# A change to a kernel

A Trainium2 kernel in raw Bass. Each change is traced through the code before it is run; then its result is given, and at the end why.

## The inputs

The reference program's inputs, by name, type and shape:

~~~text
x: float32 [50000, 128]
src: int32 [50000]
dst: int32 [50000]
L0_gnn_coeffs_t: float32 [3]
L0_gnn_lin_weight: float32 [3, 128, 128]
L0_gnn_lin_bias: float32 [3, 128]
L0_gnn_att_src: float32 [3, 1, 4, 32]
L0_gnn_att_dst: float32 [3, 1, 4, 32]
L1_gnn_W1: float32 [256, 128]
L1_gnn_b1: float32 [128]
L1_gnn_W2: float32 [128, 1]
L1_gnn_b2: float32 [1]
L1_gnn_Wl: float32 [128, 128]
L1_gnn_bl: float32 [128]
~~~

## The kernel

This version passes the check below. Parts that the changes do not touch are left out, as marked.

~~~python
import concourse.bass as bass
from concourse import mybir
from contextlib import ExitStack
F32 = mybir.dt.float32
I32 = mybir.dt.int32
ALU = mybir.AluOpType
ACT = mybir.ActivationFunctionType
AX = mybir.AxisListType
P = 128
N = 50000
E = 50000
D = 128
HEADS = 4
CH = D // HEADS
SLICES = 3
EPS = 1e-5
SLOPE = 0.2
BIG = 1e38
EC = 14
T = 2 * EC * -(-E // (P * 2 * EC))
ECHUNKS = T // EC
SLOTS = EC + 1
PAD_DST = P * T - 1
SKIP = 1 << 17
LAST_FULL = (P - 1) * T
REST = E - LAST_FULL
NC = 10
NB = 5
NB_OUT = 7
NCHUNKS = N // (P * NC)
TAIL = N - NCHUNKS * P * NC
NGROUP = 3
NGROUPS = -(-NC // NGROUP)
assert ECHUNKS % 2 == 0 and NGROUPS == 4
assert 0 < T - NCHUNKS * NC <= NGROUP
assert ((NCHUNKS - 2) // NB * NB + 2 + NB) * NC <= T + 2 * EC
XT = D + HEADS
XD = D + HEADS
HW = D + 2
PAIR = 2 * HW
AGG = D + 2
RADIX = max(P, T)
def wait_past(eng, sem, value):
    if isinstance(value, int) and value <= 0:
        return
    eng.wait_ge(sem, value)
def wait_apart(eng, past, sem, value):
    wait_past(eng, sem, value)
    if not isinstance(value, int):
        eng.sem_inc(past, 1)
class Chunk:
    def __init__(self, c, buf, turn, parts=P, tiles=NC):
        self.c, self.buf, self.turn, self.parts, self.tiles = c, buf, turn, parts, tiles
    def rows(self, table, cols):
        if self.parts == P:
            part = table[bass.ds(self.c * (P * NC), P * NC), cols]
        else:
            part = table[NCHUNKS * P * NC:N, cols]
        return part.rearrange("(p j) f -> p j f", p=self.parts)
# ... lines 60 to 65 left out
def node_chunks(eng, body, lead, buffers):
# ... lines 67 to 76 left out
    for c in range(buffers * turns, NCHUNKS + 1):
        body(*(at(c + i) for i in range(lead + 1)))
def edge_chunks(eng, body):
    body(0, 0, 0)
    body(1, 1, 0)
    with eng.Fori(1, ECHUNKS // 2) as k:
        body(2 * k, 0, k)
        body(2 * k + 1, 1, k)
class Mem:
    def __init__(self, nc, ctx, sem_ctx=None):
        self.nc, self.ctx, self.sem_ctx, self.taken = nc, ctx, sem_ctx or ctx, []
    def sb(self, name, shape, dt=F32):
        return self.ctx.enter_context(self.nc.sbuf_tensor(name, shape, dt))
    def ps(self, name, banks=1):
        return self.ctx.enter_context(self.nc.psum_tensor(name, [P, 512 * banks], F32))
    def sem(self, name):
        self.taken.append(self.sem_ctx.enter_context(self.nc.semaphore(name)))
        return self.taken[-1]
    def sems(self, name, n):
        return [self.sem(f"{name}{i}") for i in range(n)]
class Const:
    def __init__(self, m):
        self.ident = m.sb("ident", [P, P])
        self.ones = m.sb("ones", [P, P])
        self.before = m.sb("before", [P, P])
        self.upto = m.sb("upto", [P, P])
        self.proj = m.sb("proj", [P, D + 2 * HEADS])
        self.proj_bias = m.sb("proj_bias", [P, D + 2 * HEADS])
        self.w1_src = m.sb("w1_src", [P, D])
        self.w1_dst = m.sb("w1_dst", [P, D])
        self.b1 = m.sb("b1", [P, D])
        self.w2 = m.sb("w2", [P, D])
        self.b2 = m.sb("b2", [P, 1])
        self.wl = m.sb("wl", [P, D])
        self.bl = m.sb("bl", [P, D])
        self.eps = m.sb("eps", [P, 1])
        self.pool_past = m.sem("pool_past")
        self.sp_past = m.sem("sp_past")
        self.trash = m.sb("trash", [P, 1])
class Edges:
    def __init__(self, m):
        self.src = m.sb("e_src", [P, T + 2 * EC], I32)
        self.dst = m.sb("e_dst", [P, T], I32)
        self.dst_pick = m.sb("e_dst_pick", [P, T + 2 * EC], I32)
        self.put = m.sb("e_put", [P, T], I32)
        self.dst_f = m.sb("e_dst_f", [P, T])
        self.reset = m.sb("e_reset", [P, T])
        self.last = m.sb("e_last", [P, T])
        self.head_end = m.sb("e_head_end", [P, T])
        self.go_on_rev = m.sb("e_go_on_rev", [P, T])
        self.key_rev = m.sb("e_key_rev", [P, T + 2 * EC])
        self.pick_rev = m.sb("e_pick_rev", [P, T + 2 * EC], I32)
def constants(nc, m, k, coeffs, lin_weight, lin_bias, att_src, att_dst, w1, b1, w2, b2, wl, bl):
    w_all = m.sb("w_all", [P, SLICES, D])
    col_all = m.sb("col_all", [P, 3, SLICES])
    mix = m.sb("mix", [P, SLICES])
    w_mix = m.sb("w_mix", [P, D])
    cols = m.sb("cols", [P, 3])
# ... lines 135 to 141 left out
    with nc.Block() as block:
        @block.sync
        def _(sp):
            loads = [
                (w_all[:, :, :], lin_weight.rearrange("b o i -> o b i")),
                (col_all[:, 0, :], lin_bias.rearrange("b o -> o b")),
                (col_all[:, 1, :], att_src.rearrange("b q h c -> (q h c) b")),
                (col_all[:, 2, :], att_dst.rearrange("b q h c -> (q h c) b")),
                (mix[:, :], coeffs.unsqueeze(0).to_broadcast([P, SLICES])),
                (k.w1_src[:, :], w1[0:D, :]),
                (k.w1_dst[:, :], w1[D:2 * D, :]),
                (k.b1[:, :], b1.unsqueeze(0).to_broadcast([P, D])),
                (k.w2[:, :], w2.rearrange("d one -> one d").to_broadcast([P, D])),
                (k.b2[:, :], b2.unsqueeze(0).to_broadcast([P, 1])),
                (k.wl[:, :], wl[:, :]),
                (k.bl[:, :], bl.unsqueeze(0).to_broadcast([P, D])),
            ]
            with nc.allow_non_contiguous_dma(reason="small weights, once"):
                for to, of in loads:
                    sp.dma_start(to, of).then_inc(loaded, 16)
            wait_apart(sp, k.sp_past, loaded, 16 * len(loads))
            sp.sem_inc(kept, 1)
        @block.gpsimd
        def _(pool):
            wait_apart(pool, k.pool_past, filled, 1)
            nc.gpsimd.affine_select(out=k.ident[:, :], in_=k.ones[:, :], pattern=[[-1, P]], compare_op=ALU.is_equal,
                                    fill=0.0, base=0, channel_multiplier=1).then_inc(drawn, 1)
            nc.gpsimd.affine_select(out=k.before[:, :], in_=k.ones[:, :], pattern=[[1, P]], compare_op=ALU.is_gt,
                                    fill=0.0, base=0, channel_multiplier=-1).then_inc(drawn, 1)
            nc.gpsimd.affine_select(out=k.upto[:, :], in_=k.ones[:, :], pattern=[[-1, P]], compare_op=ALU.is_ge,
                                    fill=0.0, base=0, channel_multiplier=1).then_inc(drawn, 1)
            nc.gpsimd.iota(k.trash[:, :], pattern=[[0, 1]], base=N, channel_multiplier=1,
                           allow_small_or_imprecise_dtypes=True).then_inc(drawn, 1)
            wait_apart(pool, k.pool_past, drawn, 4)
        @block.vector
        def _(v):
            v.memset(k.ones[:, :], 1.0).then_inc(filled, 1)
            v.memset(k.eps[:, :], EPS)
            v.memset(eye_att[:, :], 0.0).then_inc(spread, 1)
            v.wait_ge(kept, 1)
            v.tensor_scalar(w_mix[:, :], w_all[:, 0, :], mix[:, 0:1], None, op0=ALU.mult).then_inc(mixed, 1)
            v.tensor_scalar(cols[:, :], col_all[:, :, 0], mix[:, 0:1], None, op0=ALU.mult).then_inc(mixed, 1)
            for b in range(1, SLICES):
                v.wait_ge(mixed, 2 * b)
                v.scalar_tensor_tensor(out=w_mix[:, :], in0=w_all[:, b, :], scalar=mix[:, b:b + 1], in1=w_mix[:, :],
                                       op0=ALU.mult, op1=ALU.add).then_inc(mixed, 1)
                v.scalar_tensor_tensor(out=cols[:, :], in0=col_all[:, :, b], scalar=mix[:, b:b + 1], in1=cols[:, :],
                                       op0=ALU.mult, op1=ALU.add).then_inc(mixed, 1)
            v.wait_ge(mixed, 2 * SLICES)
            v.wait_ge(spread, 1)
            v.wait_ge(drawn, 1)
            for h in range(HEADS):
                rows = slice(CH * h, CH * h + CH)
                v.tensor_copy(eye_att[rows, D + h:D + h + 1], cols[rows, 1:2])
                v.tensor_copy(eye_att[rows, D + HEADS + h:D + HEADS + h + 1], cols[rows, 2:3])
            v.tensor_copy(eye_att[:, 0:D], k.ident[:, :])
            v.tensor_scalar(bias_wide[:, :], k.ones[:, :], cols[:, 0:1], None, op0=ALU.mult).then_inc(spread, 1)
            v.wait_ge(folded, 2)
            v.tensor_copy(k.proj[:, :], ps_w[:, 0:D + 2 * HEADS])
            v.tensor_copy(k.proj_bias[:, :], ps_b[:, 0:D + 2 * HEADS]).then_inc(kept, 1)
            v.wait_ge(kept, 2)
        @block.tensor
        def _(pe):
            pe.wait_ge(spread, 2)
            pe.matmul(ps_w[:, 0:D + 2 * HEADS], w_mix[:, :], eye_att[:, :], start=True, stop=True).then_inc(folded, 1)
            pe.matmul(ps_b[:, 0:D + 2 * HEADS], bias_wide[:, :], eye_att[:, :], start=True, stop=True).then_inc(folded, 1)
def edges_in(nc, m, k, e, src, dst, flag):
    prev = m.sb("prev", [P, T], I32)
# ... lines 210 to 214 left out
    with nc.Block() as block:
        @block.sync
        def _(sp):
            wait_apart(sp, k.sp_past, blank, 1)
            loads = [
                (e.src[0:P - 1, 0:T], src[0:LAST_FULL].rearrange("(p t) -> p t", t=T)),
                (e.src[P - 1:P, 0:REST], src[LAST_FULL:E].unsqueeze(0)),
                (e.dst[0:P - 1, :], dst[0:LAST_FULL].rearrange("(p t) -> p t", t=T)),
                (e.dst[P - 1:P, 0:REST], dst[LAST_FULL:E].unsqueeze(0)),
                (prev[0:1, 1:T], dst[0:T - 1].unsqueeze(0)),
                (prev[1:P - 1, :], dst[T - 1:LAST_FULL - 1].rearrange("(p t) -> p t", t=T)),
                (prev[P - 1:P, 0:REST + 1], dst[LAST_FULL - 1:E].unsqueeze(0)),
            ]
            for to, of in loads:
                sp.dma_start(to, of).then_inc(loaded, 16)
            wait_apart(sp, k.sp_past, loaded, 16 * len(loads))
        @block.vector
        def _(v):
            v.memset(e.src[:, :], 0)
            v.memset(e.dst[:, :], PAD_DST)
            v.memset(prev[:, :], 0).then_inc(blank, 1)
            v.wait_ge(loaded, 16 * 7)
            v.tensor_copy(e.dst_f[:, :], e.dst[:, :])
            v.tensor_copy(prev_f[:, :], prev[:, :]).then_inc(step, 1)
            v.wait_ge(step, 1)
            v.tensor_tensor(falls[:, :], prev_f[:, :], e.dst_f[:, :], op=ALU.is_gt).then_inc(step, 1)
            v.wait_ge(step, 2)
            v.tensor_reduce(fall[:, :], falls[:, :], AX.X, ALU.max).then_inc(step, 1)
            v.wait_ge(counted, 1)
            v.tensor_copy(flag[:, :], ps_f[0:1, 0:1]).then_inc(step, 1)
            v.wait_ge(step, 4)
        @block.tensor
        def _(pe):
            pe.wait_ge(step, 3)
            pe.matmul(ps_f[0:1, 0:1], fall[:, :], k.ones[:, 0:1], start=True, stop=True).then_inc(counted, 1)
def edges_sorted(nc, m, k, e, flag, by_low, by_dst):
    pairs = m.sb("pairs", [P, T, 2], I32)
# ... lines 252 to 268 left out
    with nc.Block() as block:
        @block.gpsimd
        def _(pool):
            nc.gpsimd.iota(number_i[:, :], pattern=[[1, RADIX]], base=0, channel_multiplier=0).then_inc(numbered, 1)
            with pool.If(pool.value_load(flag[0:1, 0:1], min_val=0, max_val=P) != 0):
                for n, radix, table in passes:
                    with pool.Fori(0, T) as t:
                        wait_apart(pool, k.pool_past, ready, n * T + t + 1)
                        pool.indirect_dma_start(table[:, :], bass.IndirectOffsetOnAxis(at_i[:, 0:1], 0), pair[:, :],
                                                None).then_inc(sent, 16)
                        wait_apart(pool, k.pool_past, sent, 16 * (n * T + t + 1))
                        pool.sem_inc(taken, 1)
        @block.sync
        def _(sp):
            with sp.If(sp.value_load(flag[0:1, 0:1], min_val=0, max_val=P) != 0):
                for n, radix, table in passes:
                    wait_apart(sp, k.sp_past, taken, (n + 1) * T)
                    sp.dma_start(pairs[:, :, :], table.rearrange("(p t) two -> p t two", t=T)).then_inc(back, 16)
                    wait_apart(sp, k.sp_past, back, 16 * (n + 1))
        @block.tensor
        def _(pe):
            with pe.If(pe.value_load(flag[0:1, 0:1], min_val=0, max_val=P) != 0):
                for n, radix, table in passes:
                    pe.wait_ge(counted, n + 1)
                    pe.matmul(ps_c[:, 0:radix], k.ones[:, :], count[:, 0:radix], start=True, stop=True)
                    pe.matmul(ps_e[:, 0:radix], k.before[:, :], count[:, 0:radix], start=True,
                              stop=True).then_inc(summed, 1)
        @block.vector
        def _(v):
            with v.If(v.value_load(flag[0:1, 0:1], min_val=0, max_val=P) != 0):
# ... lines 299 to 307 left out
                for n, radix, table in passes:
# ... lines 309 to 330 left out
                    with v.Fori(0, T) as t:
# ... lines 332 to 338 left out
                        v.tensor_copy(at_i[:, :], at[:, :])
                        v.tensor_copy(pair[:, :], pairs[:, bass.ds(t, 1), :].rearrange("p one two -> p (one two)")).then_inc(ready, 1)
                        v.wait_ge(taken, n * T + t + 1)
                    done[0] += 2 * T
                v.wait_ge(back, 16 * len(passes))
                v.tensor_copy(e.src[:, 0:T], pairs[:, :, 0])
                v.tensor_copy(e.dst[:, :], pairs[:, :, 1]).then_inc(placed, 1)
                v.wait_ge(placed, 1)
def k_ones(k, n):
# ... lines 348 to 404 left out
NORM_STEPS = 3
def nodes_in(nc, m, k, e, x, by_src, by_dst, pairs, spent):
    src_rows = [m.sb(f"src_rows{i}", [P, NC, XT]) for i in range(NB)]
    pair_rows = [m.sb(f"pair_rows{i}", [P, NC, PAIR]) for i in range(NB)]
# ... lines 409 to 421 left out
    x_in = m.sems("in_x_landed", NB)
# ... lines 423 to 438 left out
    with nc.Block() as block:
        @block.sync
        def _(sp):
            def body(now, _1, _2, _3, coming):
                if coming:
                    wait_apart(sp, k.sp_past, stored[coming.buf], 48 * coming.turn)
                    sp.dma_start(pair_rows[coming.buf][0:coming.parts, 0:coming.tiles, 0:D],
                                 coming.rows(x, slice(0, D))).then_inc(x_in[coming.buf], 16)
                if now:
                    part = (slice(0, now.parts), slice(0, now.tiles))
                    wait_apart(sp, k.sp_past, mul_kept, now.c * NGROUPS + now.groups())
                    for table, rows, width in ((by_src, src_rows, XT), (pairs, pair_rows, PAIR)):
                        sp.dma_start(now.rows(table, slice(0, width)), rows[now.buf][part]).then_inc(stored[now.buf], 16)
                    wait_apart(sp, k.sp_past, e_kept, now.c + 1)
                    sp.dma_start(by_dst[:, bass.ds(now.c * NC, columns(now)), :],
                                 dst_rows[now.buf][:, 0:columns(now), :]).then_inc(stored[now.buf], 16)
            for sem in spent:
                sp.sem_clear(sem)
            node_chunks(sp, body, lead=4, buffers=NB)
            for h in range(NB):
                wait_apart(sp, k.sp_past, stored[h], 48 * uses(h, NB))
        @block.gpsimd
        def _(pool):
            def body(_0, _1, _2, _3, coming):
                if coming:
                    wait_apart(pool, k.pool_past, indexed, coming.c + 1)
                    wait_apart(pool, k.pool_past, stored[coming.buf], 48 * coming.turn)
                    for j in range(columns(coming)):
                        pool.indirect_dma_start(dst_rows[coming.buf][:, j, 0:D], None, x[:, :],
                                                bass.IndirectOffsetOnAxis(dst_at[coming.buf][:, j:j + 1], 0)
                                                ).then_inc(e_in[coming.buf], 16)
            node_chunks(pool, body, lead=4, buffers=NB)
        @block.vector
        def _(v):
            def indices(c, buf):
                v.tensor_copy(dst_at[buf][:, :], e.dst_pick[:, bass.ds(c * NC, NC)]).then_inc(indexed, 1)
            def statistics(ch):
                b, cols, s = ch.buf, columns(ch), small[ch.buf]
                v.wait_ge(x_in[b], 16 * (ch.turn + 1))
                norm_stats(v, lambda j: pair_rows[b][0:ch.parts, j, 0:D], stats[b], ch.parts, range(ch.tiles))
                v.wait_ge(e_in[b], 16 * NC * ch.turn + 16 * cols)
                for j in range(cols):
                    ins = v.bn_stats(stats[b][:, NC + j, :], dst_rows[b][:, j, 0:D])
# ... lines 482 to 635 left out
def attention(nc, m, k, e, by_src, by_dst, pairs, h_rev, sums, joint):
    TG = 4
    tgroups = [(j, min(TG, EC - j)) for j in range(0, EC, TG)]
    NT = len(tgroups)
# ... lines 640 to 669 left out
    W_AT, R_AT = 0, HEADS * SLOTS
# ... lines 671 to 685 left out
    PICKS = 16 * EC
    PUTS = 16 * EC
    STEPS = 14
    with nc.Block() as block:
        @block.gpsimd
        def _(pool):
            def pick(c, b, turn):
                wait_apart(pool, k.pool_past, ready, c + 1)
                for j in range(EC):
                    pool.indirect_dma_start(src_rows[b][:, j, :], None, by_src[:, :],
                                            bass.IndirectOffsetOnAxis(src_at[b][:, j:j + 1], 0)).then_inc(picked[b], 16)
            def put_rows(c, b):
                for j in range(EC):
                    if j % TG == 0:
                        wait_apart(pool, k.pool_past, rows_done, NT * c + j // TG + 1)
                    pool.indirect_dma_start(pairs[:, :], bass.IndirectOffsetOnAxis(put_at[b][:, j:j + 1], 0),
                                            out_rows[b][:, j, :], None, bounds_check=N - 1,
                                            oob_is_err=False).then_inc(put[b], 16)
            pick(0, 0, 0)
            with pool.Fori(0, ECHUNKS // 2 - 1) as t:
                pick(2 * t + 1, 1, t)
                put_rows(2 * t, 0)
                pick(2 * t + 2, 0, t + 1)
                put_rows(2 * t + 1, 1)
            pick(ECHUNKS - 1, 1, ECHUNKS // 2 - 1)
            put_rows(ECHUNKS - 2, 0)
            put_rows(ECHUNKS - 1, 1)
            for b in range(2):
                wait_apart(pool, k.pool_past, put[b], PUTS * (ECHUNKS // 2))
        @block.sync
        def _(sp):
            wait_apart(sp, k.sp_past, set_up, 1)
            def chunk(c, b, turn):
                wait_apart(sp, k.sp_past, ready, c + 1)
                sp.dma_start(dst_rows[b][:, :, :], by_dst[:, bass.ds(c * EC, EC), :]).then_inc(streamed[b], 16)
                if not (isinstance(c, int) and c == 0):
                    store_h(c - 1, 1 - b)
                wait_apart(sp, k.sp_past, picked[b], PICKS * (turn + 1))
                sp.dma_start(sums[bass.ds(c * (P * EC), P * EC), :].rearrange("(p j) f -> p (j f)", p=P),
                             zeros[:, :]).then_inc(zeroed, 16)
            def store_h(c, b):
                wait_apart(sp, k.sp_past, norm_done, NT * (c + 1))
                sp.dma_start(h_rev[:, bass.ds((ECHUNKS - 1 - c) * EC, EC), :], h_rows[b][:, :, :]).then_inc(h_out[b], 16)
            edge_chunks(sp, chunk)
            store_h(ECHUNKS - 1, 1)
            sp.dma_start(sums[P * T:P * T + P, :], zeros[:, 0:AGG]).then_inc(zeroed, 16)
            wait_apart(sp, k.sp_past, zeroed, 16 * (ECHUNKS + 1))
            for b in range(2):
                wait_apart(sp, k.sp_past, h_out[b], 16 * (ECHUNKS // 2))
        @block.vector
        def _(v):
            def indices(c, b):
                v.tensor_copy(src_at[b][:, :], e.src[:, bass.ds(c * EC, EC)]).then_inc(ready, 1)
            for b in range(2):
                indices(b, b)
# ... lines 741 to 749 left out
            v.wait_ge(set_up, 1)
            def chunk(c, b, turn):
                cols = bass.ds(c * EC, EC)
                base = c * STEPS
# ... lines 754 to 833 left out
                v.tensor_tensor(head[:, D:D + 2 * HEADS], head[:, D:D + 2 * HEADS],
                                few_sum[:, :, :].rearrange("p two h -> p (two h)"), op=ALU.add).then_inc(step, 1)
                for g, (j, n) in enumerate(tgroups):
                    v.wait_ge(mul_done, NT * c + g + 1)
# ... lines 838 to 845 left out
        def _(act):
            def chunk(c, b, turn):
                act.wait_ge(gaps, c + 1)
                act.activation(fade[:, :, 1:SLOTS], gap[:, 0, :, :], ACT.Exp).then_inc(fade_done, 1)
                act.activation(weight[:, :, 1:SLOTS], gap[:, 1, :, :], ACT.Exp).then_inc(weight_done, 1)
                act.wait_ge(fade_done, c + 1)
                act.activation(fades.rearrange("p (h f) j -> p h f j", h=HEADS),
                               fade[:, :, :].unsqueeze(2).to_broadcast([P, HEADS, CH, SLOTS]), ACT.Copy).then_inc(spread, 1)
                act.wait_ge(varied, c + 1)
                act.activation(small[:, 5, :], small[:, 4, :], ACT.Sqrt, bias=k.eps[:, :]).then_inc(rooted, 1)
                act.wait_ge(scaled, c + 1)
                if not (isinstance(turn, int) and turn == 0):
                    act.wait_ge(h_out[b], 16 * turn)
                wait_past(act, turn_done, NT * (c - 1))
                for j0, n in tgroups:
                    for j in range(j0, j0 + n):
                        ins = act.activation(h_rows[b][:, EC - 1 - j, :], out_rows[b][:, j, 0:D], ACT.Relu,
                                             bias=small[:, 7, j:j + 1], scale=small[:, 6, j:j + 1])
                    ins.then_inc(norm_done, 1)
                for g, (j, n) in enumerate(tgroups):
                    act.wait_ge(turn_done, NT * c + g + 1)
                    wait_past(act, mul_done, NT * c + g - 1)
                    act.activation(turned[g % 2][:, 0:n, :], ps_t[:, 0:n * P].rearrange("p (j f) -> p j f", j=n),
                                   ACT.Copy).then_inc(turn_kept, 1)
            edge_chunks(act, chunk)
        @block.tensor
        def _(pe):
            def chunk(c, b, turn):
                def turn_over(g):
                    j, n = tgroups[g]
                    pe.wait_ge(norm_done, NT * c + g + 1)
                    wait_past(pe, turn_kept, NT * c + g)
                    for i in range(n):
                        ins = pe.transpose(ps_t[:, i * P:(i + 1) * P], h_rows[b][:, EC - 1 - (j + i), :], k.ident[:, :])
                    ins.then_inc(turn_done, 1)
                turn_over(0)
                for g, (j, n) in enumerate(tgroups):
                    if g + 1 < NT:
                        turn_over(g + 1)
                    pe.wait_ge(turn_kept, NT * c + g + 1)
                    wait_past(pe, rows_done, NT * c + g - 1)
                    for i in range(n):
                        ins = pe.matmul(ps_p[g % 2][:, i * D:(i + 1) * D], turned[g % 2][:, i, :], k.w1_src[:, :], start=True, stop=True)
                    ins.then_inc(mul_done, 1)
            edge_chunks(pe, chunk)
def joints(nc, m, k, e, x, pairs, h_rev, joint):
    W = D + HEADS
# ... lines 893 to 903 left out
    rows = [m.sb(f"j_rows{i}", [P, PAIR]) for i in range(2)]
# ... lines 905 to 925 left out
    with nc.Block() as block:
        @block.vector
        def _(v):
# ... lines 929 to 981 left out
            for i in range(2):
# ... lines 983 to 988 left out
                link(v.tensor_tensor(rows[i][:, 0:D], rows[i][:, 0:D], xrow[i][:, 0:D], op=ALU.add))
            norm_stats(v, lambda j: rows[j][:, 0:D], stats, P, range(2)).then_inc(normed_, 1)
            norm_moments(v, stats, small, normed_, 0, P, 2)
            link(v.scalar_tensor_tensor(out=small[:, 4, :], in0=small[:, 3, :], scalar=0.25, in1=small[:, 2, :],
# ... lines 993 to 1010 left out
        def _(act):
            act.wait_ge(stage, 1)
            act.activation(fac[:, :, :], fac[:, :, :], ACT.Exp).then_inc(weighed, 1)
            act.wait_ge(stage, 3)
            act.activation(small[:, 5, :], small[:, 4, :], ACT.Sqrt, bias=k.eps[:, :]).then_inc(acts, 1)
            act.wait_ge(stage, 4)
            for i in range(2):
                act.activation(h[i][:, :], rows[i][:, 0:D], ACT.Relu, bias=small[:, 7, i:i + 1],
                               scale=small[:, 6, i:i + 1]).then_inc(h_kept, 1)
        @block.tensor
        def _(pe):
            pe.wait_ge(keyed, 1)
            for i in range(2):
                ins = pe.transpose(ps_k[:, i * P:(i + 1) * P], key[:, i:i + 1].to_broadcast([P, P]), k.ident[:, :])
            ins.then_inc(turned, 1)
            for hd in range(HEADS):
                for i in range(2):
                    ins = pe.transpose(ps_m[:, (2 * hd + i) * P:(2 * hd + i + 1) * P],
                                       part[i][:, D + hd:D + hd + 1].to_broadcast([P, P]), k.ident[:, :])
            ins.then_inc(peaks, 1)
            pe.wait_ge(masked, 1)
            pe.wait_ge(stage, 2)
            for i in range(2):
                for j in range(2):
                    ins = pe.matmul(ps_s[:, i * W:(i + 1) * W], same[j][:, i, :], scaled[:, j, :], start=(j == 0), stop=(j == 1))
            ins.then_inc(summed, 1)
            for i in range(2):
                pe.wait_ge(h_kept, 2)
                pe.transpose(ps_h[:, i * P:(i + 1) * P], h[i][:, :], k.ident[:, :]).then_inc(muls, 1)
            pe.wait_ge(stage, 5)
            for i in range(2):
                pe.matmul(ps_h[:, 256 + i * D:256 + (i + 1) * D], hT[i][:, :], k.w1_src[:, :], start=True, stop=True).then_inc(muls, 1)
        @block.gpsimd
        def _(pool):
            wait_apart(pool, k.pool_past, indexed, 1)
            for i in range(2):
                pool.indirect_dma_start(xrow[i][:, :], None, x[:, :],
                                        bass.IndirectOffsetOnAxis(key_at[i][:, 0:1], 0)).then_inc(gathered, 16)
            wait_apart(pool, k.pool_past, ready, 1)
            for i in range(2):
                pool.indirect_dma_start(pairs[:, :], bass.IndirectOffsetOnAxis(put[i][:, 0:1], 0), rows[i][:, :], None,
                                        bounds_check=N - 1, oob_is_err=False).then_inc(out, 16)
            pool.indirect_dma_start(h_rev.rearrange("p t f -> (p t) f"), bass.IndirectOffsetOnAxis(h_put[:, 0:1], 0),
                                    h[1][:, :], None, bounds_check=P * T - 1, oob_is_err=False).then_inc(out, 16)
            wait_apart(pool, k.pool_past, out, 48)
        @block.sync
        def _(sp):
            wait_apart(sp, k.sp_past, h_kept, 2)
            sp.dma_start(h_rev[:, 0:1, :].rearrange("p one f -> p (one f)"), h[0][:, :]).then_inc(tails_out, 16)
            wait_apart(sp, k.sp_past, tails_out, 16)
def messages(nc, m, k, e, halves, h_rev, sums):
    TG = 4
    tgroups = [(j, min(TG, EC - j)) for j in range(0, EC, TG)]
    NT = len(tgroups)
    VG = 3
    vgroups = [(j, min(VG, EC - j)) for j in range(0, EC, VG)]
    NV = len(vgroups)
    h_in = [m.sb(f"me_h{i}", [P, EC, D]) for i in range(2)]
    prod = [m.sb(f"me_prod{i}", [P, EC, HW]) for i in range(2)]
    out = [m.sb(f"me_out{i}", [P, EC, AGG]) for i in range(2)]
    at_in = [m.sb(f"me_at{i}", [P, EC], I32) for i in range(2)]
    at_out = [m.sb(f"me_to{i}", [P, EC], I32) for i in range(2)]
    keys = [m.sb(f"me_keys{i}", [P, EC]) for i in range(2)]
    ends = m.sb("me_ends", [P, D, SLOTS])
    xn = [m.sb(f"me_xn{i}", [P, D, SLOTS]) for i in range(2)]
    turned = [m.sb(f"me_turned{i}", [P, TG, P]) for i in range(2)]
    same = [m.sb(f"me_same{i}", [P, EC, P]) for i in range(2)]
    cross = [m.sb(f"me_cross{i}", [P, EC // 2, P]) for i in range(2)]
    cnt = [m.sb(f"me_cnt{i}", [P, EC]) for i in range(2)]
# ... lines 1080 to 1089 left out
    ps_r = m.ps("me_ps_r")
    ps_v = [m.ps(f"me_ps_v{i}") for i in range(2)]
    held = m.ps("me_held", 2)
    HF = D // 2
    keep = held[:, 0:HF * SLOTS].rearrange("p (f j) -> p f j", f=HF)
    mask = held[:, HF * SLOTS:HF * SLOTS + EC]
    assert HF * SLOTS + EC <= 2 * 512
    landed = m.sems("me_landed", 2)
    picked = m.sems("me_picked", 2)
    added = m.sem("me_added")
    ready, set_up, ends_in, keep_in, scanned = (m.sem("me_indices"), m.sem("me_set_up"), m.sem("me_ends_in"),
                                                m.sem("me_keep_in"), m.sem("me_scanned"))
    turn_done, turn_kept, q_done, q_kept, r_done, r_kept = (m.sem("me_turn_done"), m.sem("me_turn_kept"), m.sem("me_q_done"),
                                                            m.sem("me_q_kept"), m.sem("me_r_done"), m.sem("me_r_kept"))
    step, dotted, masked, msg_done, to_done, v_done, v_kept, free = (
        m.sem("me_step"), m.sem("me_dotted"), m.sem("me_masked"), m.sem("me_msg_done"), m.sem("me_to_done"),
        m.sem("me_v_done"), m.sem("me_v_kept"), m.sem("me_out_free"))
    STEPS = 4 + NT
    assert NT % 2 == 0 and TG % 2 == 0 and EC % 2 == 0 and N + 2 * P <= P * T + P
    def chunks_but_last(eng, body):
        body(0, 0, 0)
        body(1, 1, 0)
        with eng.Fori(1, ECHUNKS // 2 - 1) as k:
            body(2 * k, 0, k)
            body(2 * k + 1, 1, k)
        body(ECHUNKS - 2, 0, ECHUNKS // 2 - 1)
        body(ECHUNKS - 1, 1, ECHUNKS // 2 - 1, after=False)
    with nc.Block() as block:
        @block.gpsimd
        def _(pool):
            def pick(b, j):
                pool.indirect_dma_start(prod[b][:, j, :], None, halves[:, :],
                                        bass.IndirectOffsetOnAxis(at_in[b][:, j:j + 1], 0)).then_inc(picked[b], 16)
            def add_two(c, b, j):
                wait_apart(pool, k.pool_past, added, 16 * (EC * c + j))
                for i in (j, j + 1):
                    pool.indirect_dma_start(sums[:, :], bass.IndirectOffsetOnAxis(at_out[b][:, i:i + 1], 0),
                                            out[b][:, i, :], None, compute_op=ALU.add).then_inc(added, 16)
            def chunk(c, b, ahead=True):
                if ahead:
                    wait_apart(pool, k.pool_past, ready, c + 3)
                    pick(b, 0)
                    pick(b, 1)
                wait_apart(pool, k.pool_past, v_kept, NV * c + NV)
                wait_apart(pool, k.pool_past, to_done, c + 1)
                for j in range(0, EC, 2):
                    add_two(c, b, j)
                    if ahead and j + 2 < EC:
                        pick(b, j + 2)
                        pick(b, j + 3)
            for b in range(2):
                wait_apart(pool, k.pool_past, ready, b + 1)
                for j in range(EC):
                    pick(b, j)
            chunk(0, 0)
            chunk(1, 1)
            with pool.Fori(1, ECHUNKS // 2 - 1) as t:
                chunk(2 * t, 0)
                chunk(2 * t + 1, 1)
            chunk(ECHUNKS - 2, 0, ahead=False)
            chunk(ECHUNKS - 1, 1, ahead=False)
            wait_apart(pool, k.pool_past, added, 16 * EC * ECHUNKS)
        @block.sync
        def _(sp):
            def chunk(c, b, turn):
                wait_apart(sp, k.sp_past, ends_in, c - 1)
                sp.dma_start(h_in[b][:, :, :], h_rev[:, bass.ds(c * EC, EC), :]).then_inc(landed[b], 16)
            edge_chunks(sp, chunk)
        @block.vector
        def _(v):
            def indices(c, b):
                v.tensor_copy(keys[b][:, :], e.key_rev[:, bass.ds(c * EC, EC)])
                v.tensor_copy(at_in[b][:, :], e.pick_rev[:, bass.ds(c * EC, EC)]).then_inc(ready, 1)
            def match(c, b):
                for g, (j0, n) in enumerate(tgroups):
                    v.wait_ge(r_done, NT * c + g + 1)
                    if g == 0:
                        wait_past(v, v_done, NV * (c - 1))
                    for i in range(n):
                        j = j0 + i
                        v.scalar_tensor_tensor(out=same[b][:, j, :], in0=ps_r[:, i * P:(i + 1) * P],
                                               scalar=keys[b][:, j:j + 1], in1=k.upto[:, :],
                                               op0=ALU.is_equal, op1=ALU.mult, accum_out=cnt[b][:, j:j + 1])
                    for i in range(1, n, 2):
                        j = j0 + i
                        ins = v.scalar_tensor_tensor(out=cross[b][:, j // 2, :], in0=ps_r[:, (i - 1) * P:i * P],
# ... lines 1176 to 1188 left out
            match(0, 0)
            def chunk(c, b, turn, after=True):
                base = c * STEPS
                def at(n):
# ... lines 1193 to 1212 left out
                if not (isinstance(c, int) and c < 2):
                    v.wait_ge(added, 16 * EC * (c - 1))
                v.tensor_tensor(at_out[b][:, :], to_f[:, :], spill[:, :], op=ALU.add).then_inc(to_done, 1)
                v.wait_ge(picked[b], 16 * EC * (turn + 1))
                z = prod[b]
                for g, (j, n) in enumerate(tgroups):
                    js = slice(j, j + n)
                    v.wait_ge(q_done, NT * c + g + 1)
                    v.tensor_tensor(z[:, js, 0:D], z[:, js, 0:D], ps_q[g % 2][:, 0:n * D].rearrange("p (j f) -> p j f", j=n),
                                    op=ALU.add).then_inc(q_kept, 1)
                    v.wait_ge(q_kept, NT * c + g + 1)
                    v.scalar_tensor_tensor(out=z[:, js, 0:D], in0=z[:, js, 0:D], scalar=0.0,
                                           in1=k.w2[:, :].unsqueeze(1).to_broadcast([P, n, D]), op0=ALU.max,
                                           op1=ALU.mult).then_inc(step, 1)
                at(4 + NT)
                v.tensor_reduce(logit[:, :], z[:, :, 0:D], AX.X, ALU.add).then_inc(dotted, 1)
                v.wait_ge(dotted, c + 1)
                indices(c + 2, b)
                v.wait_ge(masked, c + 1)
                wait_past(v, v_done, NV * c)
                v.tensor_copy(msg[:, :, D:D + 1], mask.unsqueeze(2))
                v.tensor_tensor(msg[:, :, 0:D], xn[b][:, :, 1:SLOTS].rearrange("p f j -> p j f"),
                                mask.unsqueeze(2).to_broadcast([P, EC, D]), op=ALU.mult).then_inc(msg_done, 1)
            chunks_but_last(v, chunk)
        @block.scalar
        def _(act):
            def spread(c, b, turn):
                act.wait_ge(landed[b], 16 * (turn + 1))
                wait_past(act, scanned, c)
                act.activation(ends[:, :, 1:SLOTS].rearrange("p f j -> p j f"), h_in[b][:, :, :], ACT.Copy).then_inc(ends_in, 1)
                act.activation(keep[:, :, 1:SLOTS], e.go_on_rev[:, bass.ds(c * EC, EC)].unsqueeze(1).to_broadcast([P, HF, EC]),
                               ACT.Copy).then_inc(keep_in, 1)
            act.wait_ge(set_up, 1)
            spread(0, 0, 0)
            def chunk(c, b, turn, after=True):
                for g, (j, n) in enumerate(tgroups):
                    act.wait_ge(turn_done, NT * c + g + 1)
                    wait_past(act, q_done, NT * c + g - 1)
                    act.activation(turned[g % 2][:, 0:n, :], ps_t[:, 0:n * P].rearrange("p (j f) -> p j f", j=n),
                                   ACT.Copy).then_inc(turn_kept, 1)
                if after:
                    spread(c + 1, 1 - b, turn + b)
                act.wait_ge(dotted, c + 1)
                wait_past(act, msg_done, c)
                act.activation(mask, logit[:, :], ACT.Sigmoid, bias=k.b2[:, :]).then_inc(masked, 1)
                if not (isinstance(c, int) and c < 2):
                    act.wait_ge(added, 16 * EC * (c - 1))
                for g, (j, n) in enumerate(vgroups):
                    q = NV * c + g
                    act.wait_ge(v_done, q + 1)
                    act.activation(out[b][:, j:j + n, :], ps_v[(NV * b + g) % 2][:, 0:n * AGG].rearrange("p (j f) -> p j f", j=n),
                                   ACT.Copy).then_inc(v_kept, 1)
            chunks_but_last(act, chunk)
        @block.tensor
        def _(pe):
# ... lines 1268 to 1275 left out
            rows_of_keys(0, 0)
            def chunk(c, b, turn, after=True):
                def turn_over(g):
                    j, n = tgroups[g]
                    wait_past(pe, turn_kept, NT * c + g)
                    for i in range(n):
                        ins = pe.transpose(ps_t[:, i * P:(i + 1) * P], xn[b][:, :, 1 + j + i], k.ident[:, :])
                    ins.then_inc(turn_done, 1)
                pe.wait_ge(scanned, c + 1)
                turn_over(0)
                for g, (j, n) in enumerate(tgroups):
                    if g + 1 < NT:
                        turn_over(g + 1)
                    pe.wait_ge(turn_kept, NT * c + g + 1)
                    wait_past(pe, q_kept, NT * c + g - 1)
                    for i in range(n):
                        ins = pe.matmul(ps_q[g % 2][:, i * D:(i + 1) * D], turned[g % 2][:, i, :], k.w1_dst[:, :], start=True, stop=True)
                    ins.then_inc(q_done, 1)
                    if g == 1 and after:
                        rows_of_keys(c + 1, 1 - b)
                pe.wait_ge(msg_done, c + 1)
                for g, (j, n) in enumerate(vgroups):
                    q = NV * c + g
                    wait_past(pe, v_kept, q - 1)
                    for i in range(n):
                        into = ps_v[(NV * b + g) % 2][:, i * AGG:(i + 1) * AGG]
                        two = (j + i) % 2 == 0
                        ins = pe.matmul(into, same[b][:, j + i, :], msg[:, j + i, :], start=True, stop=not two)
                        if two:
                            ins = pe.matmul(into, cross[b][:, (j + i) // 2, :], msg[:, j + i + 1, :], start=False, stop=True)
                    ins.then_inc(v_done, 1)
            chunks_but_last(pe, chunk)
def nodes_out(nc, m, k, pairs, sums, out):
    x1 = [m.sb(f"no_x{i}", [P, NC, HW]) for i in range(NB_OUT)]
    total = [m.sb(f"no_total{i}", [P, NC, AGG]) for i in range(NB_OUT)]
    mixed = [m.sb(f"no_mixed{i}", [P, NC, D]) for i in range(NB_OUT)]
    turned = [m.sb(f"no_turned{i}", [P, NGROUP, P]) for i in range(2)]
    small = [m.sb(f"no_small{i}", [P, 6, NC]) for i in range(NB_OUT)]
    ps_t = [m.ps(f"no_ps_t{i}") for i in range(2)]
    ps_y = [m.ps(f"no_ps_y{i}") for i in range(2)]
    x_in = m.sems("no_x_landed", NB_OUT)
    sum_in = m.sems("no_sum_landed", NB_OUT)
    stored = m.sems("no_stored", NB_OUT)
    biased, norm_done = m.sem("no_biased"), m.sem("no_norm_done")
    step, mixed_done, turn_done, turn_kept, mul_done, y_done, res_done = (
        m.sem("no_step"), m.sem("no_mixed_done"), m.sem("no_turn_done"), m.sem("no_turn_kept"),
        m.sem("no_mul_done"), m.sem("no_y_done"), m.sem("no_res_done"))
    STEPS = 2
    with nc.Block() as block:
        @block.sync
        def _(sp):
            def body(now, *ahead):
                coming = ahead[-1]
                if coming:
                    p, n = coming.parts, coming.tiles
                    wait_apart(sp, k.sp_past, stored[coming.buf], 16 * coming.turn)
                    sp.dma_start(total[coming.buf][0:p, 0:n, :], coming.rows(sums, slice(0, AGG))).then_inc(sum_in[coming.buf], 16)
                    sp.dma_start(x1[coming.buf][0:p, 0:n, :], coming.rows(pairs, slice(0, HW))).then_inc(x_in[coming.buf], 16)
                if now:
                    wait_apart(sp, k.sp_past, res_done, now.c + 1)
                    sp.dma_start(now.rows(out, slice(0, D)), x1[now.buf][0:now.parts, 0:now.tiles, 0:D]).then_inc(stored[now.buf], 16)
            node_chunks(sp, body, lead=NB_OUT - 2, buffers=NB_OUT)
            for h in range(NB_OUT):
                wait_apart(sp, k.sp_past, stored[h], 16 * uses(h, NB_OUT))
        @block.vector
        def _(v):
            def mix(ch, g):
                p, s = ch.parts, small[ch.buf]
                q, b, j0, n = ch.group(g)
                for j in range(j0, j0 + n):
                    ins = v.scalar_tensor_tensor(out=mixed[ch.buf][0:p, j, :], in0=total[ch.buf][0:p, j, 0:D],
                                                 scalar=s[0:p, 3, j:j + 1], in1=mixed[ch.buf][0:p, j, :], op0=ALU.mult,
                                                 op1=ALU.add)
                ins.then_inc(mixed_done, 1)
            def finish(ch, g):
                q, b, j, n = ch.group(g)
# ... lines 1352 to 1354 left out
                                k.bl[0:ch.parts, :].unsqueeze(1).to_broadcast([ch.parts, n, D]), op=ALU.add).then_inc(y_done, 1)
            def settle(ch):
                x = x1[ch.buf][0:ch.parts, 0:ch.tiles, 0:D]
                v.wait_ge(y_done, ch.c * NGROUPS + ch.groups())
                v.scalar_tensor_tensor(out=x, in0=total[ch.buf][0:ch.parts, 0:ch.tiles, 0:D], scalar=0.0, in1=x,
                                       op0=ALU.max, op1=ALU.add).then_inc(res_done, 1)
            def scales(ch, part):
                p, n, s, a, x = ch.parts, ch.tiles, small[ch.buf], total[ch.buf], x1[ch.buf]
                if part == 0:
                    v.wait_ge(sum_in[ch.buf], 16 * (ch.turn + 1))
                    v.tensor_scalar(s[0:p, 0, 0:n], a[0:p, 0:n, D], 1e-9, 2.0, op0=ALU.add, op1=ALU.mult)
                    v.tensor_scalar(s[0:p, 1, 0:n], a[0:p, 0:n, D + 1], 1.0, -0.5, op0=ALU.min, op1=ALU.mult).then_inc(step, 1)
                elif part == 1:
                    v.wait_ge(step, STEPS * ch.c + 1)
                    v.reciprocal(s[0:p, 3, 0:n], s[0:p, 0, 0:n])
                    v.tensor_scalar(s[0:p, 2, 0:n], s[0:p, 1, 0:n], 1.0, None, op0=ALU.add).then_inc(step, 1)
                elif part == 2:
                    v.wait_ge(step, STEPS * ch.c + 2)
                    v.wait_ge(x_in[ch.buf], 16 * (ch.turn + 1))
                    wait_past(v, norm_done, ch.c - (NB_OUT - 1))
                    v.tensor_tensor(s[0:p, 4:6, 0:n], x[0:p, 0:n, D:HW].rearrange("p j two -> p two j"),
                                    s[0:p, 2, 0:n].unsqueeze(1).to_broadcast([p, 2, n]), op=ALU.mult).then_inc(biased, 1)
            def body(prev, now, next_, soon, coming):
                if prev:
                    settle(prev)
                if next_:
                    v.wait_ge(norm_done, next_.c + 1)
                for g in range(NGROUPS):
                    if next_ and g < next_.groups():
                        mix(next_, g)
                    if coming:
                        scales(coming, g)
                    if now and g < now.groups():
                        finish(now, g)
            node_chunks(v, body, lead=4, buffers=NB_OUT)
        @block.scalar
        def _(act):
# ... lines 1392 to 1406 left out
            def body(now, _1, soon):
                if soon:
                    act.wait_ge(biased, soon.c + 1)
                    wait_past(act, turn_done, (soon.c - (NB_OUT - 1)) * NGROUPS)
                for g in range(NGROUPS):
                    if now and g < now.groups():
# ... lines 1413 to 1446 left out
def program(nc, x, src, dst, coeffs, lin_weight, lin_bias, att_src, att_dst, w1, b1, w2, b2, wl, bl, out):
    def scratch(name, shape, dt=F32):
        return nc.dram_tensor(name, shape, dt, kind="Internal").ap()
    by_src = scratch("by_src", [N, XT])
    by_dst = scratch("by_dst", [P, T, XD])
    pairs = scratch("node_pairs", [N, PAIR])
    h_rev = scratch("h_rev", [P, T, D])
    sums = scratch("sums", [P * T + P, AGG])
    by_low, by_key = (scratch(name, [P * T, 2], I32) for name in ("edges_by_low", "edges_by_dst"))
    with ExitStack() as outer:
# ... lines 1457 to 1460 left out
        joint = {"head": shared.sb("head_state", [P, D + 2 * HEADS]), "tail": shared.sb("tail_state", [P, D + 2 * HEADS]),
                 "head_len": shared.sb("head_len", [P, 1])}
        early = ExitStack()
        spent = []
        def run(part, *args, sem_ctx=None):
            with ExitStack() as ctx:
                m = Mem(nc, ctx, sem_ctx)
                part(nc, m, k, *args)
                if sem_ctx:
                    spent.extend(m.taken)
                else:
                    early.close()
        run(constants, coeffs, lin_weight, lin_bias, att_src, att_dst, w1, b1, w2, b2, wl, bl, sem_ctx=early)
        run(edges_in, e, src, dst, flag, sem_ctx=early)
        run(edges_sorted, e, flag, by_low, by_key, sem_ctx=early)
        run(edge_marks, e, joint, sem_ctx=early)
        run(nodes_in, e, x, by_src, by_dst, pairs, spent)
        run(attention, e, by_src, by_dst, pairs, h_rev, sums, joint)
        run(joints, e, x, pairs, h_rev, joint)
        run(messages, e, pairs.rearrange("n (two f) -> (n two) f", two=2), h_rev, sums)
        run(nodes_out, pairs, sums, out)
_INS = ['x', 'src', 'dst', 'L0_gnn_coeffs_t', 'L0_gnn_lin_weight', 'L0_gnn_lin_bias', 'L0_gnn_att_src', 'L0_gnn_att_dst',
        'L1_gnn_W1', 'L1_gnn_b1', 'L1_gnn_W2', 'L1_gnn_b2', 'L1_gnn_Wl', 'L1_gnn_bl']
def kernel(**inputs):
    import numpy as _np
    import concourse.bacc as _bacc
    from concourse import mybir as _mybir
    from concourse.bass_utils import run_bass_kernel_spmd as _run
    nc = _bacc.Bacc("TRN2", target_bir_lowering=False, num_devices=1)
    arrays, args = {}, []
    for name in _INS:
        a = _np.ascontiguousarray(inputs[name])
        arrays[f"in_{name}_dram"] = a
        args.append(nc.dram_tensor(f"in_{name}_dram", a.shape, _mybir.dt.from_np(a.dtype), kind="ExternalInput").ap())
    out = nc.dram_tensor("out_0_dram", (N, D), _mybir.dt.float32, kind="ExternalOutput").ap()
    program(nc, *args, out)
    r = _run(nc, [arrays], core_ids=[0])
    return r.results[0]["out_0_dram"]
~~~

## The check

Each version is built for the chip and then run in the instruction-level simulator with its race detector on. The run must end, and the outputs must be finite and agree with the reference within bounds. A version can fail by a data race, a semaphore race, a deadlock, NaN or inf, wrong values, a read of memory that it has not written, or a refusal by the build. The simulator fills memory that was never written with NaN and refuses most reads of bytes that still belong to an earlier tile.

## Change 1, to the kernel above

~~~diff
--- before.py
+++ after.py
@@ -26,7 +26,7 @@
 REST = E - LAST_FULL
 NC = 10
 NB = 5
-NB_OUT = 7
+NB_OUT = 10
 NCHUNKS = N // (P * NC)
 TAIL = N - NCHUNKS * P * NC
 NGROUP = 3
@@ -113,6 +113,15 @@
         self.pool_past = m.sem("pool_past")
         self.sp_past = m.sem("sp_past")
         self.trash = m.sb("trash", [P, 1])
+class Ahead:
+    PIECES = NC // 2
+    def __init__(self, m):
+        self.x1 = [m.sb(f"no_x{i}", [P, NC, HW]) for i in range(NB_OUT)]
+        self.x_in = m.sems("no_x_landed", NB_OUT)
+    def fetch(self, sp, pairs, i):
+        buf, j = i // self.PIECES, 2 * (i % self.PIECES)
+        rows = pairs[buf * P * NC:(buf + 1) * P * NC, 0:HW].rearrange("(p j) f -> p j f", p=P)
+        sp.dma_start(self.x1[buf][:, j:j + 2, :], rows[:, j:j + 2, :]).then_inc(self.x_in[buf], 16)
 class Edges:
     def __init__(self, m):
         self.src = m.sb("e_src", [P, T + 2 * EC], I32)
@@ -1058,7 +1067,7 @@
             wait_apart(sp, k.sp_past, h_kept, 2)
             sp.dma_start(h_rev[:, 0:1, :].rearrange("p one f -> p (one f)"), h[0][:, :]).then_inc(tails_out, 16)
             wait_apart(sp, k.sp_past, tails_out, 16)
-def messages(nc, m, k, e, halves, h_rev, sums):
+def messages(nc, m, k, e, ahead, pairs, h_rev, sums):
     TG = 4
     tgroups = [(j, min(TG, EC - j)) for j in range(0, EC, TG)]
     NT = len(tgroups)
@@ -1105,6 +1114,12 @@
         m.sem("me_step"), m.sem("me_dotted"), m.sem("me_masked"), m.sem("me_msg_done"), m.sem("me_to_done"),
         m.sem("me_v_done"), m.sem("me_v_kept"), m.sem("me_out_free"))
     STEPS = 4 + NT
+    halves = pairs.rearrange("n (two f) -> (n two) f", two=2)
+    PIECES = 7
+    LATE = 8
+    FETCHES = NB_OUT * Ahead.PIECES
+    PACE = 3
+    LEAD = 4
     assert NT % 2 == 0 and TG % 2 == 0 and EC % 2 == 0 and N + 2 * P <= P * T + P
     def chunks_but_last(eng, body):
         body(0, 0, 0)
@@ -1151,10 +1166,23 @@
             wait_apart(pool, k.pool_past, added, 16 * EC * ECHUNKS)
         @block.sync
         def _(sp):
-            def chunk(c, b, turn):
+            def chunk(c, b, paced=True, fetches=()):
                 wait_apart(sp, k.sp_past, ends_in, c - 1)
-                sp.dma_start(h_in[b][:, :, :], h_rev[:, bass.ds(c * EC, EC), :]).then_inc(landed[b], 16)
-            edge_chunks(sp, chunk)
+                for i in range(PIECES):
+                    if paced:
+                        wait_apart(sp, k.sp_past, added, 16 * (EC * (c - PACE) + 2 * i - LEAD))
+                    js = slice(i * (EC // PIECES), (i + 1) * (EC // PIECES))
+                    sp.dma_start(h_in[b][:, js, :], h_rev[:, bass.ds(c * EC + i * (EC // PIECES), EC // PIECES), :]).then_inc(landed[b], 16)
+                    if i < len(fetches):
+                        ahead.fetch(sp, pairs, fetches[i])
+            for c in range(PACE + 1):
+                chunk(c, c % 2, paced=False)
+            with sp.Fori((PACE + 1) // 2, (ECHUNKS - LATE) // 2) as t:
+                chunk(2 * t, 0)
+                chunk(2 * t + 1, 1)
+            for i in range(LATE):
+                c = ECHUNKS - LATE + i
+                chunk(c, c % 2, fetches=range(FETCHES * i // LATE, FETCHES * (i + 1) // LATE))
         @block.vector
         def _(v):
             def indices(c, b):
@@ -1237,7 +1265,7 @@
         @block.scalar
         def _(act):
             def spread(c, b, turn):
-                act.wait_ge(landed[b], 16 * (turn + 1))
+                act.wait_ge(landed[b], 16 * PIECES * (turn + 1))
                 wait_past(act, scanned, c)
                 act.activation(ends[:, :, 1:SLOTS].rearrange("p f j -> p j f"), h_in[b][:, :, :], ACT.Copy).then_inc(ends_in, 1)
                 act.activation(keep[:, :, 1:SLOTS], e.go_on_rev[:, bass.ds(c * EC, EC)].unsqueeze(1).to_broadcast([P, HF, EC]),
@@ -1305,15 +1333,14 @@
                             ins = pe.matmul(into, cross[b][:, (j + i) // 2, :], msg[:, j + i + 1, :], start=False, stop=True)
                     ins.then_inc(v_done, 1)
             chunks_but_last(pe, chunk)
-def nodes_out(nc, m, k, pairs, sums, out):
-    x1 = [m.sb(f"no_x{i}", [P, NC, HW]) for i in range(NB_OUT)]
+def nodes_out(nc, m, k, ahead, pairs, sums, out):
+    x1, x_in = ahead.x1, ahead.x_in
     total = [m.sb(f"no_total{i}", [P, NC, AGG]) for i in range(NB_OUT)]
     mixed = [m.sb(f"no_mixed{i}", [P, NC, D]) for i in range(NB_OUT)]
     turned = [m.sb(f"no_turned{i}", [P, NGROUP, P]) for i in range(2)]
     small = [m.sb(f"no_small{i}", [P, 6, NC]) for i in range(NB_OUT)]
     ps_t = [m.ps(f"no_ps_t{i}") for i in range(2)]
     ps_y = [m.ps(f"no_ps_y{i}") for i in range(2)]
-    x_in = m.sems("no_x_landed", NB_OUT)
     sum_in = m.sems("no_sum_landed", NB_OUT)
     stored = m.sems("no_stored", NB_OUT)
     biased, norm_done = m.sem("no_biased"), m.sem("no_norm_done")
@@ -1330,7 +1357,8 @@
                     p, n = coming.parts, coming.tiles
                     wait_apart(sp, k.sp_past, stored[coming.buf], 16 * coming.turn)
                     sp.dma_start(total[coming.buf][0:p, 0:n, :], coming.rows(sums, slice(0, AGG))).then_inc(sum_in[coming.buf], 16)
-                    sp.dma_start(x1[coming.buf][0:p, 0:n, :], coming.rows(pairs, slice(0, HW))).then_inc(x_in[coming.buf], 16)
+                    if not (isinstance(coming.c, int) and coming.c < NB_OUT):
+                        sp.dma_start(x1[coming.buf][0:p, 0:n, :], coming.rows(pairs, slice(0, HW))).then_inc(x_in[coming.buf], 16)
                 if now:
                     wait_apart(sp, k.sp_past, res_done, now.c + 1)
                     sp.dma_start(now.rows(out, slice(0, D)), x1[now.buf][0:now.parts, 0:now.tiles, 0:D]).then_inc(stored[now.buf], 16)
@@ -1370,7 +1398,7 @@
                     v.tensor_scalar(s[0:p, 2, 0:n], s[0:p, 1, 0:n], 1.0, None, op0=ALU.add).then_inc(step, 1)
                 elif part == 2:
                     v.wait_ge(step, STEPS * ch.c + 2)
-                    v.wait_ge(x_in[ch.buf], 16 * (ch.turn + 1))
+                    v.wait_ge(x_in[ch.buf], 16 * (ch.turn + Ahead.PIECES))
                     wait_past(v, norm_done, ch.c - (NB_OUT - 1))
                     v.tensor_tensor(s[0:p, 4:6, 0:n], x[0:p, 0:n, D:HW].rearrange("p j two -> p two j"),
                                     s[0:p, 2, 0:n].unsqueeze(1).to_broadcast([p, 2, n]), op=ALU.mult).then_inc(biased, 1)
@@ -1477,8 +1505,10 @@
         run(nodes_in, e, x, by_src, by_dst, pairs, spent)
         run(attention, e, by_src, by_dst, pairs, h_rev, sums, joint)
         run(joints, e, x, pairs, h_rev, joint)
-        run(messages, e, pairs.rearrange("n (two f) -> (n two) f", two=2), h_rev, sums)
-        run(nodes_out, pairs, sums, out)
+        with ExitStack() as late:
+            ahead = Ahead(Mem(nc, late))
+            run(messages, e, ahead, pairs, h_rev, sums)
+            run(nodes_out, ahead, pairs, sums, out)
 _INS = ['x', 'src', 'dst', 'L0_gnn_coeffs_t', 'L0_gnn_lin_weight', 'L0_gnn_lin_bias', 'L0_gnn_att_src', 'L0_gnn_att_dst',
         'L1_gnn_W1', 'L1_gnn_b1', 'L1_gnn_W2', 'L1_gnn_b2', 'L1_gnn_Wl', 'L1_gnn_bl']
 def kernel(**inputs):
~~~

### Trace

1. The diff, in order.
 - `NB_OUT` goes from 7 to 10: ring depth of `x1`, `total`, `mixed`, `small`, and of `x_in`, `sum_in`, `stored`.
 - New class `Ahead`: owns `no_x*` and `no_x_landed*`; `fetch` loads two of ten columns.
 - `messages` takes `ahead, pairs`, builds `halves` itself, and adds `PIECES = 7`, `LATE = 8`, `FETCHES = 50`, `PACE = 3`, `LEAD = 4`.
 - Its sync stream splits each `h_in` load into seven, paces it on `added`, and issues fetches.
 - `spread` waits for `16 * PIECES * (turn + 1)`.
 - `nodes_out` takes `x1` and `x_in` from `ahead`, skips loads for static chunks below 10, and waits for `16 * (ch.turn + Ahead.PIECES)`.
 - `program` wraps both phases in `late`.

2. Constants. T = 28 * ceil(50000/3584) = 28 * 14 = 392, so ECHUNKS = 28. NCHUNKS = 39 and the tail has 80 rows; chunk ids are 0..39, four turns of ten buffers. `EC // PIECES` is 2 and `Ahead.PIECES` is 5.

3. SBUF space. `x1` is 10 * 10 * 130 * 4 = 52,000 bytes per partition. In `nodes_out`, `total` adds 52,000, `mixed` 51,200, `turned` 3,072 and `small` 2,400: 160,672. Const (about 6,200), Edges (17,696) and joint (1,092) make about 185,700. In `messages` the printed buffers plus a `msg` of 7,280 come to about 99,800; with 52,000 and 25,000 that is about 177,000. The Trainium skill's SBUF page gives about 208 KiB usable, or 212,992 bytes. The unseen remainder would have to exceed 27,000 bytes to matter. PSUM is unchanged.

4. Coverage of chunks on the sync stream. Static c = 0..3; the `Fori` has t = 2..9, so c = 4..19; the late part has c = 20..27. Every chunk appears once, in order, with b = c % 2. Columns c*14 + 2i, two wide, for i = 0..6, cover 14 exactly. The destination slices `js` match.

5. Is `h_in[b]` overwritten while still being read? `wait_apart(sp, k.sp_past, ends_in, c - 1)` still precedes all pieces. `spread(c-2)` raises `ends_in` to c-1 on its ACTIVATE, after reading. For c = 2 it waits for 1, for c = 19 it waits for 18, for c = 27 it waits for 26. Closed.

6. Can `landed` be met by the wrong DMAs? One chunk adds 7 * 16 = 112. `spread` waits for 112, 224, and so on to 112 * 14 on the last turn. Pieces of chunk c+2 are issued only after `ends_in >= c+1`, which follows the wait of `spread(c)`. The full count of seven is therefore the only way to meet the wait.

7. The new wait on `added`. Values are 16 * (14(c-3) + 2i - 4). For c = 4, i = 0 that is 16 * 10 = 160; for c = 10, i = 3 it is 16 * 100; for c = 27, i = 6 it is 16 * 344, below the final 16 * 392. No dynamic value is zero or below. Can two DMAs in flight meet it in different ways? The DMA page warns that partial increments of two transfers may fill a count. `add_two` waits for `16 * (EC * c + j)` with j even before issuing a pair, and every new wait is an even multiple of 16. Such a value is reached only when a pair has fully landed and the next has not been issued. No ambiguity arises.

8. Does pacing close a cycle? Chunk c, last piece, needs eight adds of chunk c-3. Those need `v_kept` and `to_done` of c-3, and `ready >= c` from `indices(c-1)` in the vector's chunk c-3. ScalarE in chunk c-3 calls `spread(c-2)`, which needs `h_in` of c-2, issued by sync before chunk c. For c = 4 the adds of chunk 0 need h of chunks 0 and 1, both unpaced. The vector scan in left-out lines may read the next chunk's spread, but printed `spread` calls reach only one chunk ahead. Sync's `ends_in >= c-1` needs `spread(c-2)`, also earlier. No cycle is found.

9. Fetches. The bounds 50*i//8 are 0, 6, 12, 18, 25, 31, 37, 43, 50, so lengths are 6, 6, 6, 7, 6, 6, 6, 7. None exceeds seven pieces, so all 50 are issued. Fetch 0 gives buf 0, j = 0; fetch 27 gives buf 5, j = 4; fetch 49 gives buf 9, j = 8. Rows buf*1280 onward with `(p j)` and p = 128 match `Chunk.rows` for full chunks, columns 0:130.

10. Do fetches race with writers of `pairs` or of `x1`? `pairs` is written in `nodes_in`, `attention` and `joints`; the printed code waits for `stored`, for `put[b]`, and for `out` at 48 before those blocks end. `messages` writes only `sums` through `out`, and reads `halves`. The `no_x` buffers live in `late`, around both phases, so `messages` cannot allocate over them, and they are not released before `nodes_out`. DMAs still in flight at the end of `messages` keep both memory and semaphore.

11. The `x_in` wait. Turn 0: 80, which is five pieces. Turn 1: 96; turn 3: 128. Buffers 0..9 each had five pieces, so the offset is constant, including the tail in buf 9, turn 3. The turn-1 load follows `stored[buf] >= 16`, which follows `res_done`, itself behind the vector's wait for 80. ScalarE is admitted by `biased`, after that wait.

12. Could `isinstance(coming.c, int)` miss a static chunk below 10? The body of `node_chunks` is partly left out. Sync lead is now 8; a dynamic loop starting with now = 0 would give dynamic `coming.c` 8 and 9, loading twice. The printed `wait_past(v, norm_done, ch.c - (NB_OUT - 1))` drops only non-positive integers, and in the former code such a loop would have issued a register wait for a negative value (4 - 6). This favours a first turn in plain Python and dynamic now >= 10, coming >= 18. The printed end, `range(buffers * turns, NCHUNKS + 1)`, is aligned to that form. It is not proven by a printed line.

13. Ring depth of ten. Sync at now = c loads c+8 into the buffer last used by c-2, whose store was issued in an earlier body. The vector at c needs up to c+4. The `small` reuse wait, `norm_done >= c-9`, covers chunk c-10; ScalarE's `(soon.c - 9) * NGROUPS` covers `mixed` likewise.

14. Names. The pool's `ahead=True` parameter and `*ahead` in `nodes_out` are local to their functions; sync's `chunk` in `messages` reads the outer `ahead`. `halves` is defined before use. All new operands are HBM to SBUF copies issued from SP, with contiguous inner runs.

15. Weighing. No fault follows from the printed lines. The riskiest new access is the prefetch of `x1` crossing the phase boundary, closed by `v.wait_ge(x_in[ch.buf], 16 * (ch.turn + Ahead.PIECES))` and by the scope of `late`. The remaining doubt is the unseen start of `node_chunks`. The forecast is a pass.

Verdict before the run: it passes the check (chance of passing: 86 in 100).

### Result

The version passed the check. It also gave the right result on a Trainium2 chip.

## Why change 1 passed

A near version failed with a semaphore race:

~~~text
SemaphoreRace: SP (I-6562) waits for semaphore $211 me_added >= 240, which can be met by Pool (I-6025) (incremented it to 240) and also by Pool (I-6028) (incremented it to 256): on hardware the wait may pass after either.
~~~

From that version to this one:

~~~diff
--- before.py
+++ after.py
@@ -1120,4 +1120,5 @@
     FETCHES = NB_OUT * Ahead.PIECES
     PACE = 3
+    LEAD = 4
     assert NT % 2 == 0 and TG % 2 == 0 and EC % 2 == 0 and N + 2 * P <= P * T + P
     def chunks_but_last(eng, body):
@@ -1170,10 +1171,9 @@
                 for i in range(PIECES):
                     if paced:
-                        wait_apart(sp, k.sp_past, added, 16 * (EC * (c - PACE) + i))
+                        wait_apart(sp, k.sp_past, added, 16 * (EC * (c - PACE) + 2 * i - LEAD))
                     js = slice(i * (EC // PIECES), (i + 1) * (EC // PIECES))
                     sp.dma_start(h_in[b][:, js, :], h_rev[:, bass.ds(c * EC + i * (EC // PIECES), EC // PIECES), :]).then_inc(landed[b], 16)
-                for i, fetch in enumerate(fetches):
-                    wait_apart(sp, k.sp_past, added, 16 * (EC * (c - PACE) + PIECES + i))
-                    ahead.fetch(sp, pairs, fetch)
+                    if i < len(fetches):
+                        ahead.fetch(sp, pairs, fetches[i])
             for c in range(PACE + 1):
                 chunk(c, c % 2, paced=False)
~~~

The easiest place to break was the new SP wait on `added`, a semaphore that Pool raises with two DMAs in flight. `add_two` waits for `16 * (EC * c + j)` with j even, then issues two adds with no wait between them. Only a multiple of 32 marks a fully landed pair whose successor is issued only after that count.

The near version waited for `16 * (EC * (c - PACE) + i)`. With c = 4 and i = 1 that is 16 * 15 = 240. The message names the two Pool increments, to 240 and to 256. These are likely the first two adds of chunk 1, issued together once `added` reached 224. Its fetch waits, `PIECES + i`, also took odd multiples of 16; the message does not name them.

The passing line, `16 * (EC * (c - PACE) + 2 * i - LEAD)`, keeps the multiplier even because 14, 2i and 4 are all even: 160, 192, 224 and so on to 16 * 344. The separate fetch waits are gone. The rule comes from the message, and the Trainium skill's DMA page agrees: DMAs in flight on one semaphore can fill each other's count. `landed` and `x_in` also collect several DMAs, but their waits ask for the full total (112 per chunk; 80, then 16 more per turn).

The trace in hindsight. The forecast was right. Step 7 decided it: it tied the even wait values to the pairwise waits of `add_two`, the property that the near version lacked. Step 8 is incomplete for c = 4: pieces 3 to 6 wait for 16, 18, 20 and 22 adds, so they need adds of chunk 1 as well as chunk 0. Those need `spread(2)`, whose rows are loaded unpaced, so the conclusion stands. Step 12 rested on the left-out start of `node_chunks`; the pass settles, for this configuration, that the skipped loads match the prefetched chunks. Steps 3 and 8 left unseen buffers and scan lines open; the build and the completed run close those doubts. The chip result was also right.

To carry over. When a new wait is put on a semaphore that another queue raises by DMAs issued in pairs, check that every value it can take falls where a whole pair has landed and the next pair is held back until that count.
